# A change to a kernel

A Trainium2 kernel in Tile for eight cores. Each change is traced through the code before it is run; then its result is given, and at the end why.

## The inputs

From the reference program:

~~~python
kernel_name = 'mk_flamingo_gated_d1_seqx_r8_21f7b5'
~~~

The reference program's inputs, by name, type and shape, before any split over the cores:

~~~text
x: bfloat16 [64, 64, 256]
ctx_2048: bfloat16 [64, 64, 256]
g_xattn: bfloat16 [1]
g_ffn: bfloat16 [1]
L0_xattn_Wq: bfloat16 [256, 256]
L0_xattn_Wk: bfloat16 [256, 256]
L0_xattn_Wv: bfloat16 [256, 256]
L0_ffn_w_gate: bfloat16 [1024, 256]
L0_ffn_w_up: bfloat16 [1024, 256]
L0_ffn_w_down: bfloat16 [256, 1024]
~~~

## The kernel

This version passes the check below.

~~~python
import ml_dtypes
import numpy as np
from concourse import mybir
from concourse.kernels.custom_comms.operand import get_peer_info
from concourse.libnrt import ArmIdentity
BF = mybir.dt.bfloat16
F32 = mybir.dt.float32
ALU = mybir.AluOpType
ACT = mybir.ActivationFunctionType
CORES = ("core_a", "core_b", "hbm")
N_ARMS = 128
def input_shard_spec():
    return {
        "x": (CORES, None, None),
        "ctx_2048": (CORES, None, None),
        "L0_ffn_w_gate": (CORES, None),
        "L0_ffn_w_up": (CORES, None),
        "L0_ffn_w_down": (None, CORES),
    }
def _constants():
    p = np.arange(128)
    ones8 = ((p[:, None] // 8) == (np.arange(32)[None, :] % 16)) * 0.125
    back = [(np.arange(128)[:, None] == 32 * r + (p[None, :] // 8)) for r in range(4)]
    masks = ((p[:, None] // 8) % 4) == np.arange(4)[None, :]
    return np.concatenate([ones8, masks, *back], axis=1).astype(ml_dtypes.bfloat16)
def kernel(tc, ins, outs):
    nc = tc.nc
    x_in, c_in, out = ins["x"], ins["ctx_2048"], outs[0]
    groups = [list(range(8))]
    pa_of = {ArmIdentity(k, n=N_ARMS).logical: ArmIdentity(k, n=N_ARMS).pa for k in range(N_ARMS)}
    with (
        tc.sbuf_pool(name="const", bufs=1) as cp,
        tc.sbuf_pool(name="work", bufs=1) as wp,
        tc.psum_pool(name="psB", bufs=8) as psB,
    ):
        def ps(shape, dt, name):
            return psB.tile(shape, dt, tag="B", name=name)
        wall = wp.tile([128, 8, 768], BF, name="wall")
        recv = wp.tile([128, 8, 4, 256], BF, name="recv")
        with tc.collective(replica_groups=groups, shared_outs=[wall[:], recv[:]], sems=4) as cc:
            x = wp.tile([128, 4, 256], BF, name="x")
            ctx = wp.tile([128, 4, 256], BF, name="ctx")
            wq = wp.tile([128, 2, 256], BF, name="wq")
            wkv = wp.tile([128, 2, 2, 256], BF, name="wkv")
            wgu = wp.tile([128, 2, 256], BF, name="wgu")
            wd = wp.tile([128, 2, 128], BF, name="wd")
            cons = cp.tile([128, 36 + 512], BF, name="cons")
            gg = cp.tile([128, 2], BF, name="gg")
            table = nc.inline_tensor(_constants(), name="own_consts")
            xr = x_in[:, :, :].rearrange("(t b) n d -> (b n) t d", b=2)
            cr = c_in[:, :, :].rearrange("(t b) n d -> (b n) t d", b=2)
            nc.scalar.preload_act_table_set("natural_log_exp_and_others")
            nc.sync.dma_start(x[:, 0:2, :], xr[:, 0:2, :])
            nc.scalar.dma_start(wkv[:, 0], ins["L0_xattn_Wk"][:, :].rearrange("(p two) i -> p two i", two=2))
            nc.sync.dma_start(wkv[:, 1], ins["L0_xattn_Wv"][:, :].rearrange("(p two) i -> p two i", two=2))
            nc.scalar.dma_start(ctx[:, 0:2, :], cr[:, 0:2, :])
            nc.sync.dma_start(wq[:], ins["L0_xattn_Wq"][:, :].rearrange("(o p) i -> p o i", p=128))
            nc.sync.dma_start(ctx[:, 2:4, :], cr[:, 2:4, :])
            nc.sync.dma_start(x[:, 2:4, :], xr[:, 2:4, :])
            nc.sync.dma_start(cons[:], table[:])
            nc.sync.dma_start(gg[:, 1:2], ins["g_ffn"][None, :].to_broadcast([128, 1]))
            nc.sync.dma_start(wgu[:, 0, :], ins["L0_ffn_w_gate"][:, :])
            nc.sync.dma_start(wgu[:, 1, :], ins["L0_ffn_w_up"][:, :])
            nc.sync.dma_start(wd[:], ins["L0_ffn_w_down"][:, :].rearrange("(o p) i -> p o i", p=128))
            nc.sync.dma_start(gg[:, 0:1], ins["g_xattn"][None, :].to_broadcast([128, 1]))
            zeros = cp.tile([128, 512], BF, name="zeros")
            nc.vector.memset(zeros[:], 0.0)
            ident = cp.tile([128, 128], BF, name="ident")
            nc.gpsimd.memset(ident[:], 1.0)
            nc.gpsimd.affine_select(out=ident[:], in_=ident[:], pattern=[[-1, 128]], compare_op=ALU.is_equal,
                                    fill=0.0, base=0, channel_multiplier=1)
            ident = ident[:]
            ones8 = cons[:, 0:32]
            back = [cons[:, 36 + r * 128 : 164 + r * 128] for r in range(4)]
            masks = cp.tile([128, 4], F32, name="masks")
            tg = cp.tile([128, 2], F32, name="tg")
            eps = cp.tile([128, 2], F32, name="eps")
            neghalf = cp.tile([128, 1], F32, name="neghalf")
            nc.gpsimd.memset(neghalf[:], -0.5)
            nc.gpsimd.memset(eps[:, 0:1], 1e-6)
            nc.gpsimd.memset(eps[:, 1:2], 1e-5)
            vbt = wp.tile([128, 4, 32, 9], BF, name="vb")
            nc.gpsimd.memset(vbt[:], 1.0)
            nc.gpsimd.tensor_copy(masks[:], cons[:, 32:36])
            steps = {}
            def step(f):
                steps[f.__name__.rstrip("_")] = f
                return f
            def move(eng, dst, src):
                (eng.copy if eng is nc.scalar else eng.tensor_copy)(dst, src)
            def scaled(eng, dst, src, col):
                if eng is nc.scalar:
                    eng.activation(dst, src, ACT.Copy, scale=col)
                else:
                    eng.tensor_scalar(dst, src, col, None, ALU.mult)
            def rsqrt(dst, src, e, tmp):
                nc.scalar.activation(tmp, src, ACT.Ln, bias=eps[:, e : e + 1])
                nc.scalar.activation(dst, tmp, ACT.Exp, scale=-0.5)
            def halves(h):
                return slice(h * 256, (h + 1) * 256)
            P = {}
            @step
            def fill(n):
                for i in range(n):
                    f = ps([128, 512], F32, "fill")
                    nc.tensor.matmul(f[:], zeros[:, 0:128], zeros[:], start=True, stop=True)
            st = wp.tile([128, 4, 6], F32, name="st")
            mv = wp.tile([128, 4, 2], F32, name="mv")
            rs1 = wp.tile([128, 4], F32, name="rs1")
            xn_t = wp.tile([128, 4, 256], BF, name="xn")
            @step
            def bn(h):
                for t in (h * 2, h * 2 + 1):
                    nc.vector.bn_stats(st[:, t, :], x[:, t, :])
                for t in (h * 2, h * 2 + 1):
                    nc.vector.bn_aggr(mv[:, t, :], st[:, t, :])
            @step
            def rs(h):
                hs = slice(h * 2, h * 2 + 2)
                rsqrt(rs1[:, hs], mv[:, hs, 1], 1, rs1[:, hs])
            @step
            def xn(h):
                for t in (h * 2, h * 2 + 1):
                    nc.vector.tensor_scalar(xn_t[:, t, :], x[:, t, :], mv[:, t, 0:1], rs1[:, t : t + 1], ALU.subtract, ALU.mult)
            cTt = wp.tile([128, 2, 512], BF, name="cT")
            xTt = wp.tile([128, 2, 512], BF, name="xT")
            wT = {w: wp.tile([128, 2, 256], BF, name=w + "T") for w in ("wq", "wk", "wv")}
            def transposed(key, blocks):
                P[key] = pt = ps([128, 1024], BF, key)
                for i, b in enumerate(blocks):
                    nc.tensor.transpose(pt[:, i * 128 : (i + 1) * 128], b, ident)
            def token_blocks(src, h):
                return [src[:, t, ib * 128 : (ib + 1) * 128] for ib in range(2) for t in (h * 2, h * 2 + 1)]
            def weight_blocks(src):
                return [src(ob)[:, ib * 128 : (ib + 1) * 128] for ib in range(2) for ob in range(2)]
            def untile(key, dst, eng):
                move(eng, dst, P[key][:, 0:512].rearrange("p (a b) -> p a b", a=2))
            @step
            def tc_(h):
                transposed("tc%d" % h, token_blocks(ctx, h))
            @step
            def tx(h):
                transposed("tx%d" % h, token_blocks(xn_t, h))
            @step
            def cT(h, eng):
                untile("tc%d" % h, cTt[:, :, halves(h)], eng)
            @step
            def xT(h, eng):
                untile("tx%d" % h, xTt[:, :, halves(h)], eng)
            steps["twk"] = lambda: transposed("twk", weight_blocks(lambda ob: wkv[:, ob, 0, :]))
            steps["twv"] = lambda: transposed("twv", weight_blocks(lambda ob: wkv[:, ob, 1, :]))
            steps["twq"] = lambda: transposed("twq", weight_blocks(lambda ob: wq[:, ob, :]))
            steps["wkT"] = lambda eng: untile("twk", wT["wk"][:], eng)
            steps["wvT"] = lambda eng: untile("twv", wT["wv"][:], eng)
            steps["wqT"] = lambda eng: untile("twq", wT["wq"][:], eng)
            steps["tge"] = lambda: nc.scalar.activation(tg[:], gg[:], ACT.Exp, scale=2.0)
            def gate():
                nc.vector.tensor_scalar(tg[:], tg[:], 1.0, None, ALU.add)
                nc.vector.reciprocal(tg[:], tg[:])
                nc.vector.tensor_scalar(tg[:], tg[:], -2.0, 1.0, ALU.mult, ALU.add)
            steps["tg"] = gate
            mine = wp.tile([128, 768], BF, name="mine")
            @step
            def tf():
                P["tf"] = pt = ps([128, 1024], BF, "tffn")
                for wi in range(2):
                    for ib in range(2):
                        nc.tensor.transpose(pt[:, (wi * 2 + ib) * 128 : (wi * 2 + ib + 1) * 128],
                                            wgu[:, wi, ib * 128 : (ib + 1) * 128], ident)
                for o in range(2):
                    nc.tensor.transpose(pt[:, (4 + o) * 128 : (5 + o) * 128], wd[:, o, :], ident)
            @step
            def mi(eng):
                move(eng, mine[:, 0:512], P["tf"][:, 0:512])
                scaled(eng, mine[:, 512:768], P["tf"][:, 512:768], tg[:, 1:2])
            def share_weights():
                cc.remote_dma_broadcast_einops(wall[:], mine[:], remote_sem=cc.sems[0], repeat="R p f -> S p R f")
                cc.wait_inc(cc.sems[0], 16, acquire=[wall[:]])
            steps["wall"] = share_weights
            knt = wp.tile([128, 2, 512], BF, name="kn")
            qnt = wp.tile([128, 2, 512], BF, name="qn")
            qm = wp.tile([128, 2, 4, 512], BF, name="qm")
            raw = wp.tile([128, 2, 2, 512], BF, name="raw")
            sq = wp.tile([128, 2, 2, 512], BF, name="sq")
            lnq = wp.tile([128, 2, 256], F32, name="lnq")
            rstd_t = wp.tile([128, 2, 256], BF, name="rstd")
            for c, name in enumerate("kq"):
                def proj(h, c=c):
                    P[c, h] = p = ps([128, 512], F32, "kq")
                    w, rhs = ((wT["wk"], cTt), (wT["wq"], xTt))[c]
                    for ft in range(2):
                        for ib in range(2):
                            nc.tensor.matmul(p[:, ft * 256 : (ft + 1) * 256], w[:, ib, ft * 128 : (ft + 1) * 128],
                                             rhs[:, ib, halves(h)], start=ib == 0, stop=ib == 1)
                def square(h, c=c):
                    nc.scalar.activation(sq[:, h, c, :], P[c, h][:], ACT.Square)
                def keep(h, eng, c=c):
                    move(eng, raw[:, h, c, :], P[c, h][:])
                def headsums(h, c=c):
                    if c == 0:
                        P["ss", h] = ps([128, 256], F32, "ss")
                    for ft in range(2):
                        r0 = c * 64 + ft * 32
                        nc.tensor.matmul(P["ss", h][r0 : r0 + 32, :], ones8, sq[:, h, c, ft * 256 : (ft + 1) * 256],
                                         start=True, stop=True)
                def spread(h, c=c):
                    P["rb", c, h] = rb = ps([128, 512], F32, "rb")
                    for ft in range(2):
                        nc.tensor.matmul(rb[:, ft * 256 : (ft + 1) * 256], back[c * 2 + ft], rstd_t[:, h, :],
                                         start=True, stop=True)
                def normed(h, c=c):
                    nc.vector.tensor_tensor(
                        (knt, qnt)[c][:, :, halves(h)], raw[:, h, c, :].rearrange("p (f n) -> p f n", f=2),
                        P["rb", c, h][:].rearrange("p (f n) -> p f n", f=2), ALU.mult)
                for suffix, f in zip("psrhbn", (proj, square, keep, headsums, spread, normed)):
                    steps[name + suffix] = f
            @step
            def rstd(h):
                rsqrt(rstd_t[:, h, :], P["ss", h][:], 0, lnq[:, h, :])
            @step
            def m(h, j, eng):
                scaled(eng, qm[:, :, j, halves(h)], qnt[:, :, halves(h)], masks[:, j : j + 1])
            @step
            def pv(h):
                P["pv", h] = p = ps([128, 2, 256], F32, "pv")
                wv = wT["wv"]
                for t in range(2):
                    c0 = h * 256 + t * 128
                    for ib in range(2):
                        nc.tensor.matmul(p[:, t, 0:128], cTt[:, ib, c0 : c0 + 128], wv[:, ib, 0:128],
                                         start=ib == 0, stop=ib == 1)
                    for b in range(2):
                        for ib in range(2):
                            nc.tensor.matmul(p[(1 - b) * 64 : (2 - b) * 64, t, 128:256],
                                             cTt[:, ib, c0 + b * 64 : c0 + b * 64 + 64], wv[:, ib, 128:256],
                                             start=ib == 0, stop=ib == 1)
            @step
            def vb(t, eng):
                scaled(eng, vbt[:, t, :, 0:8], P["pv", t // 2][:, t % 2, :].rearrange("p (h d) -> p h d", d=8), tg[:, 0:1])
            ex = wp.tile([128, 4, 4, 4, 2, 64], BF, name="ex")
            on = wp.tile([128, 4, 256], BF, name="on")
            x2 = wp.tile([128, 4, 256], BF, name="x2")
            rec = wp.tile([128, 4, 32], F32, name="rec")
            @step
            def S(t, g):
                P["s", t, g] = sp = ps([128, 512], F32, "s")
                for ft in range(2):
                    for b in range(2):
                        tok = slice(t * 128 + b * 64, t * 128 + b * 64 + 64)
                        r = (b + ft) % 2
                        nc.tensor.matmul(
                            sp[r * 64 : (r + 1) * 64, :].rearrange("p (j f n) -> p j f n", j=4, f=2)[:, :, ft, :],
                            knt[g * 32 : (g + 1) * 32, ft, tok], qm[g * 32 : (g + 1) * 32, ft, :, tok],
                            start=True, stop=True)
            @step
            def E(t, g):
                nc.scalar.activation(ex[:, t, g].rearrange("p j f n -> p (j f n)"), P["s", t, g][:], ACT.Exp, scale=8.0**-0.5)
            @step
            def M(t, g):
                if g == 0:
                    P["po", t] = [ps([128, 16, 9], F32, "po") for _ in range(2)]
                for j in range(4):
                    for ft in range(2):
                        i = g * 4 + j
                        for b in range(2):
                            r = (b + ft) % 2
                            rows = slice(r * 64, (r + 1) * 64)
                            nc.tensor.matmul(P["po", t][ft][b * 64 : (b + 1) * 64, i, :], ex[rows, t, g, j, ft, :],
                                             vbt[rows, t, ft * 16 + i, :], start=True, stop=True)
            @step
            def pr(t):
                for ft in range(2):
                    nc.vector.reciprocal(rec[:, t, ft * 16 : (ft + 1) * 16], P["po", t][ft][:, :, 8])
            @step
            def pn(t):
                for ft in range(2):
                    nc.vector.tensor_tensor(
                        on[:, t, ft * 128 : (ft + 1) * 128].rearrange("p (h d) -> p h d", d=8), P["po", t][ft][:, :, 0:8],
                        rec[:, t, ft * 16 : (ft + 1) * 16].unsqueeze(2).to_broadcast([128, 16, 8]), ALU.mult)
            steps["px"] = lambda t: nc.vector.tensor_tensor(x2[:, t, :], on[:, t, :], x[:, t, :], ALU.add)
            xmt = wp.tile([128, 4, 256], BF, name="xm")
            xn2 = wp.tile([128, 2, 512], BF, name="xn2")
            hid = wp.tile([128, 8, 512], BF, name="hid")
            res = wp.tile([128, 4, 256], BF, name="res")
            st2 = wp.tile([128, 4, 6], F32, name="st2")
            mv2 = wp.tile([128, 4, 2], F32, name="mv2")
            rs2 = wp.tile([128, 4], F32, name="rs2")
            act = wp.tile([128, 4, 2, 512], BF, name="act")
            steps["pb"] = lambda t: nc.vector.bn_stats(st2[:, t, :], x2[:, t, :])
            steps["pa"] = lambda t: nc.vector.bn_aggr(mv2[:, t, :], st2[:, t, :])
            steps["pe"] = lambda t: nc.vector.tensor_scalar(rs2[:, t : t + 1], mv2[:, t, 1:2], 1e-5, None, ALU.add)
            steps["pw"] = lambda t: nc.gpsimd.tensor_tensor(rs2[:, t : t + 1], rs2[:, t : t + 1], neghalf[:], ALU.pow)
            steps["xm"] = lambda t: nc.vector.tensor_scalar(
                xmt[:, t, :], x2[:, t, :], mv2[:, t, 0:1], rs2[:, t : t + 1], ALU.subtract, ALU.mult)
            @step
            def tm(t):
                P["tm", t] = pt = ps([128, 2, 128], BF, "tm")
                for ib in range(2):
                    nc.tensor.transpose(pt[:, ib, :], xmt[:, t, ib * 128 : (ib + 1) * 128], ident)
            steps["xt"] = lambda t: nc.vector.tensor_copy(xn2[:, :, t * 128 : (t + 1) * 128], P["tm", t][:])
            steps["tab"] = lambda: nc.scalar.preload_act_table_set("silu_and_others")
            for c, name in enumerate("GU"):
                def hidden(t, r, c=c):
                    P["gu", c, t, r] = p = ps([128, 512], F32, "gu")
                    for k in range(4):
                        for ib in range(2):
                            c0 = c * 256 + ib * 128
                            nc.tensor.matmul(p[:, k * 128 : (k + 1) * 128], wall[:, r * 4 + k, c0 : c0 + 128],
                                             xn2[:, ib, t * 128 : (t + 1) * 128], start=ib == 0, stop=ib == 1)
                steps[name] = hidden
            steps["L"] = lambda t, r: nc.scalar.activation(act[:, t, r, :], P["gu", 0, t, r][:], ACT.Silu)
            steps["H"] = lambda t, r: nc.vector.tensor_tensor(
                hid[:, r * 4 : r * 4 + 4, t * 128 : (t + 1) * 128], P["gu", 1, t, r][:].rearrange("p (k n) -> p k n", k=4),
                act[:, t, r, :].rearrange("p (k n) -> p k n", k=4), ALU.mult)
            @step
            def O(t):
                P["o", t] = p = ps([128, 256], F32, "pd")
                for o in range(8):
                    nc.tensor.matmul(p[:], hid[:, o, t * 128 : (t + 1) * 128], wall[:, o, 512:768], start=o == 0, stop=o == 7)
            steps["R"] = lambda t: nc.vector.tensor_tensor(res[:, t, :], P["o", t][:], x2[:, t, :], ALU.add)
            steps["send"] = lambda *tiles: send(1 + max(0, tiles[-1] - 1), list(tiles))
            orr = out[:, :, :].rearrange("(r t b) n d -> (b n) r t d", r=8, b=2)
            first = [True]
            def send(sem, tiles):
                hs = slice(tiles[0], tiles[-1] + 1)
                for arm in tc.SwitchCoreId([mybir.EngineType.Pool, mybir.EngineType.SP], n=N_ARMS):
                    rank = arm.logical % 8
                    if rank != 0:
                        peer = get_peer_info(arm.pa, pa_of[arm.logical - rank])
                        cc.remote_dma(
                            recv[:, rank, hs, :], res[:, hs, :], remote_sem=cc.sems[sem],
                            pid=peer.peer_pid, routing_id=peer.peer_routing_id, dma_engine_mask=peer.peer_dma_mask)
                    else:
                        total = sum(
                            bin(get_peer_info(pa_of[arm.logical + r], arm.pa).peer_dma_mask).count("1") for r in range(1, 8))
                        cc.wait_inc(cc.sems[sem], total, acquire=[recv[:, :, hs, :]])
                        nc.sync.dma_start(orr[:, 0, hs, :], res[:, hs, :])
                        for t in tiles:
                            nc.sync.dma_start(orr[:, 1:8, t, :], recv[:, 1:8, t, :])
            V, A = nc.vector, nc.scalar
            E = mybir.EngineType
            order = """
                fill:6 bn0 twk rs0 tc0 wkT.A xn0 cT0.A twq tc1 tx0 wqT.V bn1 twv cT1.A xT0.V rs1 wvT.V kp0 xn1 qp0 ks0
                tx1 qs0 xT1.V tge kh0 qh0 qr0.V kr0.A kp1 tg rstd0 qp1 qb0 ks1 qn0 m02.V m01.V kh1 qs1 m03.V kb0 qh1
                m00.V pv0 tf kn0 qr1.A rstd1 qb1 vb0.A vb1.A S00 E00 kr1.V S01 qn1 S03 S02 kb1 mi.V m12.V E01 kn1 E02
                S12 M00 E03 m10.V M01 S11 S10 S13 M02 m13.V M03 pr0 pv1 m11.V E11 pn0 px0 E10 vb3.V E12 E13 pb0 S23 M10
                S20 pa0 M11 S21 vb2.A S22 pe0 E20 pw0 E21 M12 M13 pr1 S31 S30 E22 pn1 E23 xm0 M20 S32 wall M21 tm0 px1
                M22 E30 pb1 E31 xt0 pa1 M23 S33 pr2 pe1 pn2 M30 G01 px2 pw1 E32 M31 G00 E33 U01 pb2 M32 tab xm1 pa2 tm1
                pe2 xt1 M33 U00 pw2 pr3 L01 G10 xm2 L00 pn3 tm2 px3 G11 xt2 pb3 pa3 pe3 L10 U10 G20 G21 U20 H01 U11 pw3
                H00 L11 xm3 tm3 O0 H10 L20 H20 xt3 H11 G30 L21 R0 U21 L30 G31 L31 H21 U30 U31 O1 H30 O2 H31 R1 send01 R2
                send2 O3 R3 send3
            """
            with tc.manual_schedule(engines={E.PE, E.Activation, E.DVE}):
                for step in order.split():
                    name, _, where = step.partition(".")
                    name, _, cols = name.partition(":")
                    head = name.rstrip("0123456789")
                    idx = [int(c) for c in name[len(head) :]]
                    args = idx + ([{"V": V, "A": A}[where]] if where else []) + ([int(cols)] if cols else [])
                    steps[head](*args)
~~~

## The check

Each version is built for the chip and then run in the instruction-level simulator with its race detector on. The run must end, and the outputs must be finite and agree with the reference within bounds. A version can fail by a data race, a semaphore race, a deadlock, NaN or inf, wrong values, a read of memory that it has not written, or a refusal by the build. The simulator fills memory that was never written with NaN and refuses most reads of bytes that still belong to an earlier tile. Tile gives a tile its slot at its first write; tiles of one tag take their slots in the order in which the code first writes them, while other ready work may be reordered; a deadlock over slots is found when the kernel is built.

## Change 1, to the kernel above

~~~diff
--- before.py
+++ after.py
@@ -21,8 +21,10 @@
     p = np.arange(128)
     ones8 = ((p[:, None] // 8) == (np.arange(32)[None, :] % 16)) * 0.125
     back = [(np.arange(128)[:, None] == 32 * r + (p[None, :] // 8)) for r in range(4)]
+    half = (p[:, None] // 64 == np.arange(128)[None, :] // 64) * 1.0
+    eye2 = (p[:, None] % 64) == np.arange(64)[None, :]
     masks = ((p[:, None] // 8) % 4) == np.arange(4)[None, :]
-    return np.concatenate([ones8, masks, *back], axis=1).astype(ml_dtypes.bfloat16)
+    return np.concatenate([ones8, masks, *back, half, eye2], axis=1).astype(ml_dtypes.bfloat16)
 def kernel(tc, ins, outs):
     nc = tc.nc
     x_in, c_in, out = ins["x"], ins["ctx_2048"], outs[0]
@@ -44,7 +46,7 @@
             wkv = wp.tile([128, 2, 2, 256], BF, name="wkv")
             wgu = wp.tile([128, 2, 256], BF, name="wgu")
             wd = wp.tile([128, 2, 128], BF, name="wd")
-            cons = cp.tile([128, 36 + 512], BF, name="cons")
+            cons = cp.tile([128, 36 + 512 + 192], BF, name="cons")
             gg = cp.tile([128, 2], BF, name="gg")
             table = nc.inline_tensor(_constants(), name="own_consts")
             xr = x_in[:, :, :].rearrange("(t b) n d -> (b n) t d", b=2)
@@ -57,12 +59,13 @@
             nc.sync.dma_start(wq[:], ins["L0_xattn_Wq"][:, :].rearrange("(o p) i -> p o i", p=128))
             nc.sync.dma_start(ctx[:, 2:4, :], cr[:, 2:4, :])
             nc.sync.dma_start(x[:, 2:4, :], xr[:, 2:4, :])
-            nc.sync.dma_start(cons[:], table[:])
+            nc.sync.dma_start(cons[:, 0:548], table[:, 0:548])
             nc.sync.dma_start(gg[:, 1:2], ins["g_ffn"][None, :].to_broadcast([128, 1]))
             nc.sync.dma_start(wgu[:, 0, :], ins["L0_ffn_w_gate"][:, :])
             nc.sync.dma_start(wgu[:, 1, :], ins["L0_ffn_w_up"][:, :])
             nc.sync.dma_start(wd[:], ins["L0_ffn_w_down"][:, :].rearrange("(o p) i -> p o i", p=128))
             nc.sync.dma_start(gg[:, 0:1], ins["g_xattn"][None, :].to_broadcast([128, 1]))
+            nc.sync.dma_start(cons[:, 548:740], table[:, 548:740])
             zeros = cp.tile([128, 512], BF, name="zeros")
             nc.vector.memset(zeros[:], 0.0)
             ident = cp.tile([128, 128], BF, name="ident")
@@ -71,14 +74,24 @@
                                     fill=0.0, base=0, channel_multiplier=1)
             ident = ident[:]
             ones8 = cons[:, 0:32]
+            batch_ones = [cons[:, 548 + b * 64 : 612 + b * 64] for b in range(2)]
+            eye2 = cons[:, 676:740]
+            ones_col = cp.tile([128, 1], BF, name="ones_col")
+            nc.gpsimd.memset(ones_col[:], 1.0)
+            ones_col = ones_col[:]
+            eps2 = cp.tile([128, 1], F32, name="eps2")
+            nc.gpsimd.memset(eps2[:], 1e-5)
             back = [cons[:, 36 + r * 128 : 164 + r * 128] for r in range(4)]
             masks = cp.tile([128, 4], F32, name="masks")
             tg = cp.tile([128, 2], F32, name="tg")
-            eps = cp.tile([128, 2], F32, name="eps")
+            eps = cp.tile([128, 1], F32, name="eps")
             neghalf = cp.tile([128, 1], F32, name="neghalf")
             nc.gpsimd.memset(neghalf[:], -0.5)
-            nc.gpsimd.memset(eps[:, 0:1], 1e-6)
-            nc.gpsimd.memset(eps[:, 1:2], 1e-5)
+            nc.gpsimd.memset(eps[0:64, :], 1e-6)
+            nc.gpsimd.memset(eps[64:128, :], 1e-11)
+            epsvar = cp.tile([128, 64], BF, name="epsvar")
+            nc.gpsimd.memset(epsvar[:], 1e-6 / 256)
+            epsvar = epsvar[:]
             vbt = wp.tile([128, 4, 32, 9], BF, name="vb")
             nc.gpsimd.memset(vbt[:], 1.0)
             nc.gpsimd.tensor_copy(masks[:], cons[:, 32:36])
@@ -94,7 +107,7 @@
                 else:
                     eng.tensor_scalar(dst, src, col, None, ALU.mult)
             def rsqrt(dst, src, e, tmp):
-                nc.scalar.activation(tmp, src, ACT.Ln, bias=eps[:, e : e + 1])
+                nc.scalar.activation(tmp, src, ACT.Ln, bias=e)
                 nc.scalar.activation(dst, tmp, ACT.Exp, scale=-0.5)
             def halves(h):
                 return slice(h * 256, (h + 1) * 256)
@@ -106,8 +119,7 @@
                     nc.tensor.matmul(f[:], zeros[:, 0:128], zeros[:], start=True, stop=True)
             st = wp.tile([128, 4, 6], F32, name="st")
             mv = wp.tile([128, 4, 2], F32, name="mv")
-            rs1 = wp.tile([128, 4], F32, name="rs1")
-            xn_t = wp.tile([128, 4, 256], BF, name="xn")
+            xc_t = wp.tile([128, 4, 256], BF, name="xc")
             @step
             def bn(h):
                 for t in (h * 2, h * 2 + 1):
@@ -115,13 +127,9 @@
                 for t in (h * 2, h * 2 + 1):
                     nc.vector.bn_aggr(mv[:, t, :], st[:, t, :])
             @step
-            def rs(h):
-                hs = slice(h * 2, h * 2 + 2)
-                rsqrt(rs1[:, hs], mv[:, hs, 1], 1, rs1[:, hs])
-            @step
             def xn(h):
                 for t in (h * 2, h * 2 + 1):
-                    nc.vector.tensor_scalar(xn_t[:, t, :], x[:, t, :], mv[:, t, 0:1], rs1[:, t : t + 1], ALU.subtract, ALU.mult)
+                    nc.vector.tensor_scalar(xc_t[:, t, :], x[:, t, :], mv[:, t, 0:1], None, ALU.subtract)
             cTt = wp.tile([128, 2, 512], BF, name="cT")
             xTt = wp.tile([128, 2, 512], BF, name="xT")
             wT = {w: wp.tile([128, 2, 256], BF, name=w + "T") for w in ("wq", "wk", "wv")}
@@ -140,13 +148,20 @@
                 transposed("tc%d" % h, token_blocks(ctx, h))
             @step
             def tx(h):
-                transposed("tx%d" % h, token_blocks(xn_t, h))
+                transposed("tx%d" % h, token_blocks(xc_t, h))
             @step
             def cT(h, eng):
                 untile("tc%d" % h, cTt[:, :, halves(h)], eng)
             @step
             def xT(h, eng):
                 untile("tx%d" % h, xTt[:, :, halves(h)], eng)
+            xsq = wp.tile([128, 2, 512], BF, name="xsq")
+            @step
+            def xq(h, eng):
+                if eng is nc.scalar:
+                    eng.activation(xsq[:, :, halves(h)], xTt[:, :, halves(h)], ACT.Square)
+                else:
+                    eng.tensor_tensor(xsq[:, :, halves(h)], xTt[:, :, halves(h)], xTt[:, :, halves(h)], ALU.mult)
             steps["twk"] = lambda: transposed("twk", weight_blocks(lambda ob: wkv[:, ob, 0, :]))
             steps["twv"] = lambda: transposed("twv", weight_blocks(lambda ob: wkv[:, ob, 1, :]))
             steps["twq"] = lambda: transposed("twq", weight_blocks(lambda ob: wq[:, ob, :]))
@@ -197,12 +212,17 @@
                 def keep(h, eng, c=c):
                     move(eng, raw[:, h, c, :], P[c, h][:])
                 def headsums(h, c=c):
-                    if c == 0:
+                    if ("ss", h) not in P:
                         P["ss", h] = ps([128, 256], F32, "ss")
+                    ss = P["ss", h]
+                    if c == 1:
+                        for ib in range(2):
+                            nc.tensor.matmul(ss[64:128, :], epsvar, xsq[:, ib, halves(h)], start=ib == 0, stop=False,
+                                             skip_group_check=True)
                     for ft in range(2):
                         r0 = c * 64 + ft * 32
-                        nc.tensor.matmul(P["ss", h][r0 : r0 + 32, :], ones8, sq[:, h, c, ft * 256 : (ft + 1) * 256],
-                                         start=True, stop=True)
+                        nc.tensor.matmul(ss[r0 : r0 + 32, :], ones8, sq[:, h, c, ft * 256 : (ft + 1) * 256],
+                                         start=c == 0, stop=True, skip_group_check=True)
                 def spread(h, c=c):
                     P["rb", c, h] = rb = ps([128, 512], F32, "rb")
                     for ft in range(2):
@@ -216,7 +236,7 @@
                     steps[name + suffix] = f
             @step
             def rstd(h):
-                rsqrt(rstd_t[:, h, :], P["ss", h][:], 0, lnq[:, h, :])
+                rsqrt(rstd_t[:, h, :], P["ss", h][:], eps[:], lnq[:, h, :])
             @step
             def m(h, j, eng):
                 scaled(eng, qm[:, :, j, halves(h)], qnt[:, :, halves(h)], masks[:, j : j + 1])
@@ -243,7 +263,9 @@
             rec = wp.tile([128, 4, 32], F32, name="rec")
             @step
             def S(t, g):
-                P["s", t, g] = sp = ps([128, 512], F32, "s")
+                P["s", t, g] = ps([128, 512], F32, "s")
+                scores_into(P["s", t, g], t, g)
+            def scores_into(sp, t, g):
                 for ft in range(2):
                     for b in range(2):
                         tok = slice(t * 128 + b * 64, t * 128 + b * 64 + 64)
@@ -251,7 +273,7 @@
                         nc.tensor.matmul(
                             sp[r * 64 : (r + 1) * 64, :].rearrange("p (j f n) -> p j f n", j=4, f=2)[:, :, ft, :],
                             knt[g * 32 : (g + 1) * 32, ft, tok], qm[g * 32 : (g + 1) * 32, ft, :, tok],
-                            start=True, stop=True)
+                            start=True, stop=True, skip_group_check=True)
             @step
             def E(t, g):
                 nc.scalar.activation(ex[:, t, g].rearrange("p j f n -> p (j f n)"), P["s", t, g][:], ACT.Exp, scale=8.0**-0.5)
@@ -259,6 +281,8 @@
             def M(t, g):
                 if g == 0:
                     P["po", t] = [ps([128, 16, 9], F32, "po") for _ in range(2)]
+                attend(t, g)
+            def attend(t, g):
                 for j in range(4):
                     for ft in range(2):
                         i = g * 4 + j
@@ -294,20 +318,24 @@
                 xmt[:, t, :], x2[:, t, :], mv2[:, t, 0:1], rs2[:, t : t + 1], ALU.subtract, ALU.mult)
             @step
             def tm(t):
-                P["tm", t] = pt = ps([128, 2, 128], BF, "tm")
+                P["tm", t] = ps([128, 2, 128], BF, "tm")
+                flip(t)
+            def flip(t):
                 for ib in range(2):
-                    nc.tensor.transpose(pt[:, ib, :], xmt[:, t, ib * 128 : (ib + 1) * 128], ident)
+                    nc.tensor.transpose(P["tm", t][:, ib, :], xmt[:, t, ib * 128 : (ib + 1) * 128], ident)
             steps["xt"] = lambda t: nc.vector.tensor_copy(xn2[:, :, t * 128 : (t + 1) * 128], P["tm", t][:])
             steps["tab"] = lambda: nc.scalar.preload_act_table_set("silu_and_others")
+            def hidden(t, r, c):
+                for k in range(4):
+                    for ib in range(2):
+                        c0 = c * 256 + ib * 128
+                        nc.tensor.matmul(P["gu", c, t, r][:, k * 128 : (k + 1) * 128], wall[:, r * 4 + k, c0 : c0 + 128],
+                                         xn2[:, ib, t * 128 : (t + 1) * 128], start=ib == 0, stop=ib == 1)
             for c, name in enumerate("GU"):
-                def hidden(t, r, c=c):
-                    P["gu", c, t, r] = p = ps([128, 512], F32, "gu")
-                    for k in range(4):
-                        for ib in range(2):
-                            c0 = c * 256 + ib * 128
-                            nc.tensor.matmul(p[:, k * 128 : (k + 1) * 128], wall[:, r * 4 + k, c0 : c0 + 128],
-                                             xn2[:, ib, t * 128 : (t + 1) * 128], start=ib == 0, stop=ib == 1)
-                steps[name] = hidden
+                def new_hidden(t, r, c=c):
+                    P["gu", c, t, r] = ps([128, 512], F32, "gu")
+                    hidden(t, r, c)
+                steps[name] = new_hidden
             steps["L"] = lambda t, r: nc.scalar.activation(act[:, t, r, :], P["gu", 0, t, r][:], ACT.Silu)
             steps["H"] = lambda t, r: nc.vector.tensor_tensor(
                 hid[:, r * 4 : r * 4 + 4, t * 128 : (t + 1) * 128], P["gu", 1, t, r][:].rearrange("p (k n) -> p k n", k=4),
@@ -319,6 +347,80 @@
                     nc.tensor.matmul(p[:], hid[:, o, t * 128 : (t + 1) * 128], wall[:, o, 512:768], start=o == 0, stop=o == 7)
             steps["R"] = lambda t: nc.vector.tensor_tensor(res[:, t, :], P["o", t][:], x2[:, t, :], ALU.add)
             steps["send"] = lambda *tiles: send(1 + max(0, tiles[-1] - 1), list(tiles))
+            ok = wp.tile([128, 2, 64], BF, name="ok")
+            clamped = wp.tile([128, 2, 64], F32, name="clamped")
+            low = wp.tile([1, 2], F32, name="low")
+            flag = wp.tile([1, 2], mybir.dt.int32, name="flag")
+            @step
+            def fg(h):
+                r = rec[:, h * 2 : h * 2 + 2, :].rearrange("p t i -> p (t i)")
+                nc.gpsimd.tensor_scalar(clamped[:, h, :], r, 1e25, 1e-25, ALU.min, ALU.max)
+                nc.gpsimd.tensor_tensor(ok[:, h, :], clamped[:, h, :], r, ALU.is_equal)
+            @step
+            def fp(h):
+                P["ok", h] = p = ps([128, 64], F32, "okc")
+                nc.tensor.matmul(p[0:1, :], ones_col, ok[:, h, :], start=True, stop=True)
+            @step
+            def fd(h):
+                nc.vector.tensor_reduce(low[0:1, h : h + 1], P["ok", h][0:1, :], mybir.AxisListType.X, ALU.min)
+                nc.vector.tensor_scalar(flag[0:1, h : h + 1], low[0:1, h : h + 1], 127.5, None, ALU.is_lt)
+            @step
+            def fl(h):
+                P["bad", h] = nc.values_load(
+                    flag[0:1, h : h + 1], min_val=0, max_val=1,
+                    engines=(mybir.EngineType.PE, mybir.EngineType.Activation, mybir.EngineType.DVE))
+            mx = wp.tile([128, 8], F32, name="mx")
+            diag = wp.tile([128, 4, 2, 64], BF, name="diag")
+            shift = wp.tile([128, 512], F32, name="shift")
+            shifted = wp.tile([128, 512], F32, name="shifted")
+            def softmax_true_max(t, g, p0, p1):
+                rows = slice(g * 32, (g + 1) * 32)
+                for b in range(2):
+                    tok = slice(t * 128 + b * 64, t * 128 + b * 64 + 64)
+                    for j in range(4):
+                        for ft in range(2):
+                            c0 = (j * 2 + ft) * 64
+                            nc.tensor.matmul(p0[b * 64 : (b + 1) * 64, c0 : c0 + 64], qm[rows, ft, j, tok], knt[rows, ft, tok],
+                                             start=True, stop=True, skip_group_check=True)
+                nc.vector.tensor_reduce(mx[:], p0[:].rearrange("p (i m) -> p i m", i=8), mybir.AxisListType.X, ALU.max)
+                nc.vector.tensor_tensor(
+                    diag[:].rearrange("p j f n -> p (j f) n"), eye2.unsqueeze(1).to_broadcast([128, 8, 64]),
+                    mx[:].unsqueeze(2).to_broadcast([128, 8, 64]), ALU.mult)
+                for b in range(2):
+                    for ft in range(2):
+                        r = (b + ft) % 2
+                        nc.tensor.matmul(p1[r * 64 : (r + 1) * 64, :].rearrange("p (j f n) -> p j f n", j=4, f=2)[:, :, ft, :],
+                                         batch_ones[b], diag[:, :, ft, :], start=True, stop=True, skip_group_check=True)
+                nc.vector.tensor_copy(shift[:], p1[:])
+                scores_into(p0, t, g)
+                nc.vector.tensor_tensor(shifted[:], p0[:], shift[:], ALU.subtract)
+                nc.scalar.activation(ex[:, t, g].rearrange("p j f n -> p (j f n)"), shifted[:], ACT.Exp, scale=8.0**-0.5)
+            @step
+            def guard(h):
+                with tc.If(P["bad", h] > 0):
+                    p0, p1 = ps([128, 512], F32, "p0"), ps([128, 512], F32, "p1")
+                    for t in (h * 2, h * 2 + 1):
+                        for g in range(4):
+                            softmax_true_max(t, g, p0, p1)
+                    for t in (h * 2, h * 2 + 1):
+                        P["po", t] = [p[:, 0:144].rearrange("p (i d) -> p i d", d=9) for p in (p0, p1)]
+                        for g in range(4):
+                            attend(t, g)
+                        for k in ("pr", "pn", "px", "pb", "pa"):
+                            steps[k](t)
+                        rsqrt(rs2[:, t : t + 1], mv2[:, t, 1:2], eps2[:], rs2[:, t : t + 1])
+                        steps["xm"](t)
+                        P["tm", t] = ps([128, 2, 128], BF, "tm")
+                        flip(t)
+                        steps["xt"](t)
+                    nc.scalar.preload_act_table_set("silu_and_others")
+                    for t in (h * 2, h * 2 + 1):
+                        for r in range(2):
+                            for c, p in enumerate((p0, p1)):
+                                P["gu", c, t, r] = p
+                                hidden(t, r, c)
+                            steps["L"](t, r)
+                            steps["H"](t, r)
             orr = out[:, :, :].rearrange("(r t b) n d -> (b n) r t d", r=8, b=2)
             first = [True]
             def send(sem, tiles):
@@ -340,15 +442,15 @@
             V, A = nc.vector, nc.scalar
             E = mybir.EngineType
             order = """
-                fill:6 bn0 twk rs0 tc0 wkT.A xn0 cT0.A twq tc1 tx0 wqT.V bn1 twv cT1.A xT0.V rs1 wvT.V kp0 xn1 qp0 ks0
-                tx1 qs0 xT1.V tge kh0 qh0 qr0.V kr0.A kp1 tg rstd0 qp1 qb0 ks1 qn0 m02.V m01.V kh1 qs1 m03.V kb0 qh1
-                m00.V pv0 tf kn0 qr1.A rstd1 qb1 vb0.A vb1.A S00 E00 kr1.V S01 qn1 S03 S02 kb1 mi.V m12.V E01 kn1 E02
-                S12 M00 E03 m10.V M01 S11 S10 S13 M02 m13.V M03 pr0 pv1 m11.V E11 pn0 px0 E10 vb3.V E12 E13 pb0 S23 M10
-                S20 pa0 M11 S21 vb2.A S22 pe0 E20 pw0 E21 M12 M13 pr1 S31 S30 E22 pn1 E23 xm0 M20 S32 wall M21 tm0 px1
-                M22 E30 pb1 E31 xt0 pa1 M23 S33 pr2 pe1 pn2 M30 G01 px2 pw1 E32 M31 G00 E33 U01 pb2 M32 tab xm1 pa2 tm1
-                pe2 xt1 M33 U00 pw2 pr3 L01 G10 xm2 L00 pn3 tm2 px3 G11 xt2 pb3 pa3 pe3 L10 U10 G20 G21 U20 H01 U11 pw3
-                H00 L11 xm3 tm3 O0 H10 L20 H20 xt3 H11 G30 L21 R0 U21 L30 G31 L31 H21 U30 U31 O1 H30 O2 H31 R1 send01 R2
-                send2 O3 R3 send3
+                fill:6 twk tc0 bn0 wkT.A xn0 twq tx0 tc1 cT0.V xT0.A kp0 wqT.V bn1 ks0 qp0 twv qs0 kh0 xn1 kr0.A tx1 tge
+                xq0.V qh0 cT1.V kp1 xT1.V xq1.V rstd0 ks1 qp1 qr0.V tg qs1 qb0 kb0 wvT.A kh1 qn0 qh1 kn0 m02.A m01.V pv0
+                m00.V m03.V rstd1 S11 S00 qr1.V kr1.V qb1 E11 S01 S02 E00 qn1 S03 vb0.V S10 S12 kb1 E02 E01 m10.V E10
+                E03 tf pv1 M00 m13.A m11.V mi.V M01 S13 m12.V kn1 M02 M03 vb1.V E12 pr0 S21 S30 E13 pn0 E21 M10 px0
+                vb2.A M11 M12 M13 pb0 pr1 pa0 pe0 S23 S20 S31 E20 S22 E23 E22 S32 E30 E31 E32 pn1 M20 vb3.V M21 pw0 px1
+                M22 xm0 pb1 M23 tm0 S33 wall M30 pr2 fg0 xt0 fp0 M31 pa1 pn2 G00 pe1 pw1 M32 G01 px2 E33 M33 pb2 pa2 xm1
+                pe2 U00 pr3 tm1 pw2 U01 xt1 tab G11 pn3 G10 fg1 xm2 px3 L00 L01 pb3 tm2 fp1 U10 pa3 xt2 pe3 pw3 fd0 L11
+                U11 G20 H00 L10 G21 xm3 H10 tm3 U20 H11 xt3 U21 fl0 G30 L20 H01 guard0 O1 fd1 L21 O0 G31 L30 U30 U31 H20
+                H21 R1 R0 send01 fl1 L31 H30 H31 guard1 O3 R3 send3 O2 R2 send2
             """
             with tc.manual_schedule(engines={E.PE, E.Activation, E.DVE}):
                 for step in order.split():
~~~

### Trace

1. Hunks in order.
- `_constants`: adds `half` (128 columns) and `eye2` (64), so the table is 32+4+512+192 = 740 wide.
- `cons` grows to 740 and is loaded by two DMAs, 0:548 and 548:740.
- New SBUF tiles: `ones_col`, `eps2`, `epsvar`. `eps` becomes [128,1] with two values by partition half.
- `rsqrt` takes a bias AP; `rs1`/`rs` vanish; `xn` only subtracts the mean into `xc_t`.
- `xsq`/`xq` are new. `headsums` for c==1 adds `epsvar` matmuls into `ss[64:128]`.
- `S`, `M`, `tm` and `hidden` are split into allocator and body.
- New: `fg`, `fp`, `fd`, `fl`, `softmax_true_max`, and `guard` under `tc.If`, with tag-B tiles `p0`, `p1`, `tm`.
- `order` is rewritten.

2. Is the new normalisation the same function? Before, q = W·xc·r with r² = 1/(var+1e-5), then divided by sqrt(mean q² + 1e-6). Multiplying through by 1/r gives q'/sqrt(mean q'² + 1e-6·var + 1e-11). `epsvar` is 1e-6/256 and the two `ib` matmuls sum `xsq` over 2×128 features, giving 1e-6·var. `nc.gpsimd.memset(eps[64:128, :], 1e-11)` supplies the rest, and k rows 0:64 keep 1e-6. The two formulas agree.

3. Do the written-bits survive in `ss`? For h=0, `kh0` writes rows 0:32 and 32:64 with `start=True`. `qh0` then runs ib=0 `start=True` on 64:128, clearing only quadrants 2 and 3 of that bank. The Trainium skill's PSUM page states that a first matmul clears the bank across only the quadrants it writes. ib=1 adds; `ones8` at r0=64 and r0=96 has `start=c == 0`, hence False, and adds on set bits. All 128×256 elements are written before `rstd`. The k sums are untouched.

4. Who writes `xsq` before `qh`? `xT0.A` precedes `xq0.V`, which precedes `qh0`; `xT1.V xq1.V` precede `qh1`. Both `ib` planes are covered by `xsq[:, :, halves(h)]`. No `rs` name remains in `order`, and `rs1` has no reader left.

5. Constants by index: 548+b*64 for b=0 is 548:612, for b=1 612:676, and `eye2` is 676:740. The 740-column table matches. `half` columns b*64.. are one exactly on rows of batch b, so the slice sums that batch's diagonal. Only `guard` reads them, after the second DMA by tile dependency.

6. Are dependencies in `order` forward anywhere? Half 0: `m02.A m01.V ... m00.V m03.V` and `kn0` precede `S11`. Half 1: `m10.V m13.A m11.V m12.V` and `kn1` precede `S21`. `vb0.V` precedes `M00`, `vb1.V` precedes `M10`, `vb2.A` and `vb3.V` precede `M20` and `M30` (M20 uses only vb2). `E33` sits just before `M33`. `G00` follows `wall` and `xt0`; `G11` follows `xt1`; `G20` follows `xt2`; `G30` follows `xt3`. `mi.V` follows `tf` and `tg`. `qs1` precedes `qh1`. Each `pw` precedes its `xm`. `fg0` follows `pr1`, `fg1` follows `pr3`. Every producer stands earlier.

7. Does tag "B" with eight slots ever run out? Live counts, releasing at the last reader in the list: after `tx1` 5 (tc1, qp0, twv, ss0, tx1). After `kb1` 7 (pv0, S01, S02, S03, S10, S12, kb1). After `M00` 7 (pv0, S12, kb1, tf, pv1, two po). After `S31` 7 (pv1, S30, two po, S23, S20, S31). After `U01` 8 (two po3, fp0, G00, G01, U00, tm1, U01); `xt1` frees one, `G11` makes 8; `pn3` frees two before `G10`. After `U10` 8 (fp0, U00, U01, G11, G10, tm2, fp1, U10); `xt2` and `fd0` free two, `L11` one, before `U11`. The count never exceeds eight outside the guard.

8. Inside `guard0`, is there room? After `L20 H01` the live tiles are fp1's okc, G21, U20, U21 and G30: five. `p0`, `p1` and one `tm` make eight. The t=0 `tm` is read by `steps["xt"](t)` before t=1 allocates the next, so one slot serves both. No reader needed for release inside the block lies outside it. Before `guard1`, `H30 H31` have run and `R1 R0` freed the O tiles, so nothing is live. The feared slot cycle does not form.

9. Does `guard` use an engine that lacks the register? `fl` loads for PE, Activation and DVE. The body calls matmul, transpose, `nc.vector` and `nc.scalar` only; the Pool step `pw` is replaced by `rsqrt(rs2..., eps2[:], ...)`. `eps2` is 1e-5, matching `pe`. The `If` therefore touches only the three loaded engines.

10. Does `guard` rebuild everything downstream? For h=0 it rewrites `ex`, `rec`, `on`, `x2`, `mv2`, `rs2`, `xmt`, `xn2`, `act` and `hid` for t=0,1. `O1`, `O0`, `R1`, `R0` and `send01` come after it. For h=1, `O3 R3 send3 O2 R2 send2` follow `guard1`. `ex` is written for all g before the first `attend`, so `p0` and `p1` can be reused as `po`; `pn` reads them before `hidden` overwrites. Each `L`/`H` pair reads before the next r overwrites. The PSUM accesses of PE, DVE and ACT are ordered through the tile's dependencies.

11. Activation tables: the body runs Exp and Ln while silu may be active, and then calls `preload_act_table_set("silu_and_others")` ahead of its Silu steps. Both exits leave the same set. How a load before the inner Exp is placed is not in the printed lines; the Trainium skill says the back end normally puts a load before each activation that needs one. In the main path `tab` stands after `E33`, the last Exp.

12. Is the flag right on ordinary data? `fg` clamps `rec` to [1e-25, 1e25] and compares; normal sums give ok=1. `fp` sums 128 ones to 128, `fd` takes the minimum 128, and 128 < 127.5 is false, so flag=0. `rec` is SBUF, so Pool never touches PSUM. `ok` in bf16 holds 0 or 1 exactly. `fp` writes row 0 only, and `fd` reads `[0:1, :]` only. DVE converts to int32 on output. `fd0` precedes `fl0` and `fd1` precedes `fl1`, so no unwritten flag is loaded.

13. Are two row tiles of PE colliding in a bank within `softmax_true_max`? For one g, all score matmuls use the same rows g*32. `p0` is next written for g+1 after DVE read `p0` for `shifted`, itself after the earlier writes. `p1` is written from K=128. In `attend`, b=0 and b=1 use different rows but land in quadrants 0-1 and 2-3 of the tile. No same-quadrant conflict.

14. Send semaphores: `send01` gives 1, `send3` gives 3, `send2` gives 2, each with its own `recv` range; sems=4 covers index 3. Swapping 3 and 2 swaps both senders and receiver alike. Senders' `res` tiles are written by the preceding `R`.

15. Weighing: no fault was followed to a failure. The riskiest new access is the slot use in `guard0`, exactly eight, closed by `steps["xt"](t)` reading `tm` before the next allocation. The residual doubt is the builder's treatment of `If` and register loads under the manual schedule. The forecast is a pass.

Verdict before the run: it passes the check (chance of passing: 82 in 100).

### Result

The version was refused by the build.

~~~text
AssertionError: tensor_tensor on nc.gpsimd: is_equal with in0 dt.float32, in1 dt.float32 and out dt.bfloat16 has no Pool-engine datapath: with a floating-point out the Pool engine runs only pow, or add, subtract and mult on floating-point inputs (neuron-cc: NCC_IBIR766 "the Pool engine only supports pow/add/subtract/mult for float TensorTensor", or NCC_IXCG966 / NCC_IXCG083 when in0 is a 32- or 64-bit integer); use nc.vector.tensor_tensor
~~~

## Trying a fix

The message names a `tensor_tensor` on `nc.gpsimd`: `is_equal`, both inputs float32, output bfloat16. With a floating-point output the Pool engine runs only pow, or add, subtract and mult on floating-point inputs. Change 1 set this off in `fg`: `clamped` and `rec` are F32, `ok` is BF, and `nc.gpsimd.tensor_tensor(ok[:, h, :], clamped[:, h, :], r, ALU.is_equal)` compares them. Step 12 followed the values of this comparison but not whether the engine offers it. The repair tried here supplies the same 0/1 flags from an engine whose `tensor_tensor` can compare floats; the message names `nc.vector.tensor_tensor`. Keeping `ok` in BF preserves the operand type of the `fp` matmul. The clamp on the line above was traced first and was not refused, and the other Pool `tensor_tensor`, in `pw`, uses the permitted `pow`.

~~~diff
--- before.py
+++ after.py
@@ -356,5 +356,5 @@
                 r = rec[:, h * 2 : h * 2 + 2, :].rearrange("p t i -> p (t i)")
                 nc.gpsimd.tensor_scalar(clamped[:, h, :], r, 1e25, 1e-25, ALU.min, ALU.max)
-                nc.gpsimd.tensor_tensor(ok[:, h, :], clamped[:, h, :], r, ALU.is_equal)
+                nc.vector.tensor_tensor(ok[:, h, :], clamped[:, h, :], r, ALU.is_equal)
             @step
             def fp(h):
~~~

The comparison leaves Pool, so the refused form is gone, and `ok` still receives 0 or 1. Vector now waits for Pool's clamp, but that clamp needs only `pr` results that stand earlier in `order`, so no cycle is expected. No PSUM tile is added; the main list still peaks at eight and `guard0` also reaches exactly eight. The larger doubt is a hidden refusal or ordering fault in `values_load` or the `If` under the manual schedule. Chance of passing: 75 in 100.

The patched version deadlocked.

~~~text
concourse.bass_interp.DeadlockException: Deadlock detected!
Tile p0_940 (needed by I-939, BassTileConditionalBlock from kernel.py::400) is waiting for a slot of tag 'B' of pool 'psB' (bufs=8); only 5 of that tag's slots are held (by gu_882, gu_896, gu_907, gu_928, okc_844), but this control-flow block can't start until as many are free as its body uses.
If the tiles on a line above must be live at the same time, raise bufs= for their tag or give some of them another tag.
Core 0, ins I-1404, InstMatmult from kernel.py::347 deadlocked waiting for instruction I-1384, InstTensorTensor from kernel.py::340 to complete in instruction I-1404
Core 0, ins I-1404, InstMatmult from kernel.py::347 deadlocked waiting for instruction I-1327, InstMatmult from kernel.py::325 to start in instruction I-1404
[cut]
~~~

### A second try, on top of the first

The refusal over `is_equal` is gone, and a slot fault it hid now shows. Message: `p0_940` waits for tag 'B', `bufs=8`, with five slots held by `gu_882`, `gu_896`, `gu_907`, `gu_928` and `okc_844`; a control-flow block needs all the slots its body uses before it starts. The output is cut. At `guard0` the unread tiles are G21, U20, U21, G30 and the second `okc`, leaving three slots. The body allocates `p0`, `p1` and a `tm` for each `t`, four tiles; likely both `tm` count, so step 8's reuse between them does not help. Readers such as `L21`, `H20` and `fd1` stand behind `guard0` in `order`, hence the cycle. One repair is to free at least one slot first. Moving `fd1` and `L21` ahead frees two. `guard1` finds all eight free, so it needs nothing.

~~~diff
--- before.py
+++ after.py
@@ -450,5 +450,5 @@
                 M22 xm0 pb1 M23 tm0 S33 wall M30 pr2 fg0 xt0 fp0 M31 pa1 pn2 G00 pe1 pw1 M32 G01 px2 E33 M33 pb2 pa2 xm1
                 pe2 U00 pr3 tm1 pw2 U01 xt1 tab G11 pn3 G10 fg1 xm2 px3 L00 L01 pb3 tm2 fp1 U10 pa3 xt2 pe3 pw3 fd0 L11
-                U11 G20 H00 L10 G21 xm3 H10 tm3 U20 H11 xt3 U21 fl0 G30 L20 H01 guard0 O1 fd1 L21 O0 G31 L30 U30 U31 H20
+                U11 G20 H00 L10 G21 xm3 H10 tm3 U20 H11 xt3 U21 fl0 G30 L20 H01 fd1 L21 guard0 O1 O0 G31 L30 U30 U31 H20
                 H21 R1 R0 send01 fl1 L31 H30 H31 guard1 O3 R3 send3 O2 R2 send2
             """
~~~

With `fd1` and `L21` first, only U20, U21 and G30 are held at `guard0`: five slots are free against four tiles in the body. Both moved steps read results of `fp1` and `G21`, already issued, and touch other columns or tiles than the guard. After the block the count peaks at seven, at `U31`. The remaining risk is a larger slot demand than four, or a fault in the `If` or the receives that the deadlock hid. Chance of passing: 80 in 100.

The patched version passed the check.

The run confirms both cures together: the comparison builds on Vector and the block of `guard0` gets its slots, though no printed line shows that its body ran; the patched version was not run on a chip. The first patch gives up a Pool comparison. The second only moves `fd1` and `L21` ahead of the block. One move alone, or one shared `tm` in the body, might do. Try 1's "`guard0` also reaches exactly eight" is false: five held plus four body tiles make nine.

## Why change 1 failed

The first message supplies the Pool rule; the passing kernel's only Pool `tensor_tensor` used `pow`, which that rule permits.

The second rule comes from the deadlock message: a control-flow block that creates all its tiles of the tag in its body, at most `bufs` of them, starts only when as many slots of the tag are free as its body uses. A reader placed behind the block cannot free a slot for it when that reader's engine must pass the block first. The body of `guard0` creates four tiles of tag "B", and the readers that would make room, `fd1` among them, stood behind it in `order`. That both `tm` tiles count is likely, since three free slots were not enough; the message does not break the demand down. Before the change there was no `tc.If` in the kernel, so a tile needed only its own slot at its first write, and one freed shortly before served.

On a chip. The build refuses this version, so no program exists and nothing reaches a chip.

The trace in hindsight. Step 12 took legal memory for a legal instruction: it checked that `rec` is in SBUF and that bf16 holds 0 or 1, but never the pairing of engine, operation and dtypes. The printed code held a warning. `is_equal` in a Pool `tensor_tensor` first appears in this change; the Pool `affine_select` that takes it is another instruction. The exact list of allowed operations had to be known.

Step 8 counted the five held tiles rightly and went wrong on the body. It wrote "`p0`, `p1` and one `tm` make eight", letting one slot serve both `tm` tiles as in straight-line code. The run shows that three free slots did not suffice. Counting each tile the body creates gives four, one more than was free, and would have shown the risk from the printed code.

Step 15 named the slots of `guard0` as the riskiest access but held them closed by the reuse of `tm`, and passed over `fg`. Step 7's count for the code outside the guard holds on recounting.

To carry over. When a change adds a Pool `tensor_tensor`, check its ALU operation together with the input and output dtypes, besides the memory of its operands. When it adds an `If` that creates tiles, count every tile of the tag in the body against the slots free before the block. If too few are free, place enough of the readers that free them ahead of it.
